# A change to a kernel

A Trainium2 kernel in Tile for eight cores. Each change is traced through the code before it is run; then its result is given, and at the end why.

## The inputs

From the reference program:

~~~python
kernel_name = 'mk_flamingo_gated_d1_seqx_r4_00dab9'
~~~

The reference program's inputs, by name, type and shape, before any split over the cores:

~~~text
x: bfloat16 [4, 512, 512]
ctx_512: bfloat16 [4, 512, 128]
g_xattn: bfloat16 [1]
g_ffn: bfloat16 [1]
L0_xattn_Wq: bfloat16 [512, 512]
L0_xattn_Wkv_expand: bfloat16 [1024, 128]
L0_xattn_Wout: bfloat16 [512, 512]
L0_ffn_w_gating: bfloat16 [2, 512, 2048]
L0_ffn_w_linear: bfloat16 [2048, 512]
~~~

## The kernel

This version passes the check below.

~~~python
import numpy as np
import ml_dtypes
import concourse.tile as tile
import concourse.bass as bass
from concourse import mybir
from concourse.masks import make_identity
from concourse.libnrt import ArmIdentity
from concourse.kernels.custom_comms.operand import get_peer_info
ALL = ("core_a", "core_b", "hbm")
BF = mybir.dt.bfloat16
F32 = mybir.dt.float32
U16 = mybir.dt.uint16
I32 = mybir.dt.int32
ALU = mybir.AluOpType
ACT = mybir.ActivationFunctionType
POOL = mybir.EngineType.Pool
SCALE = float(1.0 / np.sqrt(np.float32(32.0)))
EPS = 1e-5
MIN16 = 1.5 * 2.0 ** -6
def input_shard_spec():
    return {
        "x": (("core_a", "core_b"), None, None),
        "ctx_512": (("core_a", "core_b"), None, None),
        "L0_ffn_w_gating": (None, None, ALL),
        "L0_ffn_w_linear": (ALL, None),
    }
def quant_bf16(nc, tmp, out, in_, shape, tag):
    t = tmp.tile([128] + shape, U16, name="qt" + tag)
    m = tmp.tile([128] + shape, BF, name="qm" + tag)
    r = tmp.tile([128] + shape, BF, name="qr" + tag)
    nc.vector.tensor_scalar(out=t[:], in0=in_.bitcast(U16), scalar1=0x7F80, scalar2=0x40,
                            op0=ALU.bitwise_and, op1=ALU.bitwise_or)
    nc.vector.tensor_scalar(out=m[:], in0=t[:].bitcast(BF), scalar1=MIN16, scalar2=16.0,
                            op0=ALU.max, op1=ALU.mult)
    nc.vector.tensor_tensor(out=r[:], in0=in_, in1=m[:], op=ALU.add)
    nc.vector.tensor_tensor(out=out, in0=r[:], in1=m[:], op=ALU.subtract)
def kernel(tc, ins, outs):
    nc = tc.nc
    x, ctx = ins["x"], ins["ctx_512"]
    wq, wkv, wout = ins["L0_xattn_Wq"], ins["L0_xattn_Wkv_expand"], ins["L0_xattn_Wout"]
    wg, wl = ins["L0_ffn_w_gating"], ins["L0_ffn_w_linear"]
    gx, gf = ins["g_xattn"], ins["g_ffn"]
    out = outs[0]
    groups = [list(range(8))]
    pid = nc.sync.partition_id()
    par = nc.sync.snap(pid % 2)
    tri = (np.arange(128)[:, None] <= (2 * np.arange(64)[None, :] + np.arange(2)[:, None, None]))
    mask_d = nc.inline_tensor(np.concatenate([tri, tri], axis=2).astype(ml_dtypes.bfloat16), name="mask_tri")
    with (
        tc.sbuf_pool(name="const", bufs=1) as const,
        tc.sbuf_pool(name="work", bufs=2) as work,
        tc.sbuf_pool(name="qtmp", bufs=2) as qtmp,
        tc.sbuf_pool(name="ffn", bufs=3) as ffn,
        tc.psum_pool(name="ps_t", bufs=2) as ps_t,
        tc.psum_pool(name="ps_a", bufs=2) as ps_a,
        tc.psum_pool(name="ps_s", bufs=2) as ps_s,
        tc.manual_schedule(engines={mybir.EngineType.PE, mybir.EngineType.Activation, mybir.EngineType.DVE}),
    ):
        ctx_sb = const.tile([128, 4, 128], BF, name="ctx_sb")
        nc.scalar.dma_start(out=ctx_sb[:], in_=ctx[0].rearrange("(p k) f -> p k f", p=128))
        wkv_sb = const.tile([128, 8, 128], BF, name="wkv_sb")
        nc.scalar.dma_start(out=wkv_sb[:], in_=wkv.rearrange("(p k) f -> p k f", p=128))
        x_sb = const.tile([128, 2, 512], BF, name="x_sb")
        xv = x[0].rearrange("(b p two) d -> p b two d", p=128, two=2)
        nc.sync.dma_start(out=x_sb[:], in_=xv[:, :, bass.ds(par, 1), :].rearrange("p b o d -> p b (o d)"))
        wq_sb = const.tile([128, 4, 512], BF, name="wq_sb")
        nc.sync.dma_start(out=wq_sb[:], in_=wq.rearrange("(k p) f -> p k f", p=128))
        wg_sb = const.tile([128, 2, 4, 256], BF, name="wg_sb")
        for g in range(2):
            nc.sync.dma_start(out=wg_sb[:, g], in_=wg[g].rearrange("(k p) f -> p k f", p=128))
        mask = const.tile([128, 128], BF, name="mask")
        nc.sync.dma_start(out=mask[:], in_=mask_d[bass.ds(par, 1)].rearrange("o p c -> p (o c)"))
        wout_sb = const.tile([128, 4, 512], BF, name="wout_sb")
        nc.sync.dma_start(out=wout_sb[:], in_=wout.rearrange("(k p) f -> p k f", p=128))
        wl_sb = const.tile([128, 2, 512], BF, name="wl_sb")
        nc.sync.dma_start(out=wl_sb[:], in_=wl.rearrange("(k p) f -> p k f", p=128))
        g_sb = const.tile([128, 2], BF, name="g_sb")
        nc.sync.dma_start(out=g_sb[:, 0:1], in_=gx.rearrange("(o a) -> o a", o=1).to_broadcast((128, 1)))
        nc.sync.dma_start(out=g_sb[:, 1:2], in_=gf.rearrange("(o a) -> o a", o=1).to_broadcast((128, 1)))
        warm = const.tile([128, 512], BF, name="warm")
        nc.vector.memset(warm[:], 0.0)
        neghalf = const.tile([128, 1], F32, name="neghalf")
        nc.gpsimd.memset(neghalf[:], -0.5)
        ident = const.tile([128, 128], BF, name="ident")
        make_identity(nc, ident[:])
        qpad = const.tile([128, 4, 4, 256], BF, name="qpad")
        for g in range(4):
            nc.gpsimd.memset(qpad[:, g].bitcast(F32), 0.0)
        v1 = const.tile([128, 4, 16, 33], BF, name="v1")
        nc.gpsimd.memset(v1[:, :, :, 32:33], 1.0)
        P = [const.tile([128, 16, 256], BF, name="P0"), const.tile([128, 16, 512], BF, name="P1")]
        for b in range(2):
            nc.gpsimd.memset(P[b][:, :, 0:64].bitcast(F32), 0.0)
        warm_e = const.tile([128, 1], F32, name="warm_e")
        nc.scalar.activation(out=warm_e[:], in_=warm[:, 0:1], func=ACT.Exp)
        th = const.tile([128, 2], F32, name="th")
        pw = ps_a.tile([128, 512], F32, name="pa")
        for i in range(7):
            nc.tensor.matmul(pw[:], lhsT=warm[:, 0:128], rhs=warm[:], start=True, stop=True)
        def transposes(srcs):
            pt = ps_t.tile([128, 1024], BF, name="pt")
            for i, s in enumerate(srcs):
                nc.tensor.transpose(pt[:, i * 128:(i + 1) * 128], s, ident[:])
            return pt
        def layernorm_stats(src, name):
            st = work.tile([128, 6], F32, name=name + "st")
            mv = work.tile([128, 2], F32, name=name + "mv")
            rstd = work.tile([128, 1], F32, name=name + "rs")
            nc.vector.bn_stats(out=st[:], in_=src)
            nc.vector.bn_aggr(out=mv[:], in_=st[:])
            ve = work.tile([128, 1], F32, name=name + "ve")
            nc.vector.tensor_scalar(out=ve[:], in0=mv[:, 1:2], scalar1=EPS, scalar2=None, op0=ALU.add)
            nc.gpsimd.tensor_tensor(out=rstd[:], in0=ve[:], in1=neghalf[:], op=ALU.pow)
            return mv[:, 0:1], rstd[:]
        kT = const.tile([128, 4, 512], BF, name="kT")
        wqT = const.tile([128, 4, 512], BF, name="wqT")
        woutT = const.tile([128, 4, 512], BF, name="woutT")
        xnT = const.tile([128, 4, 256], BF, name="xnT")
        ctxT = const.tile([128, 512], BF, name="ctxT")
        wkvT = const.tile([128, 1024], BF, name="wkvT")
        def kproj(g):
            pk = ps_a.tile([128, 512], F32, name="pa")
            nc.tensor.matmul(pk[:], lhsT=wkvT[:, g * 128:(g + 1) * 128], rhs=ctxT[:], start=True, stop=True)
            nc.scalar.copy(out=kT[:, g, :], in_=pk[:])
        def vproj(k):
            pv = ps_a.tile([128, 512], F32, name="pa")
            nc.tensor.matmul(pv[:], lhsT=ctxT[:, k * 128:(k + 1) * 128], rhs=wkvT[:, 512:1024], start=True, stop=True)
            nc.scalar.copy(out=v1[:, k, :, 0:32], in_=pv[:].rearrange("p (h d) -> p h d", d=32))
        def wT(dst, src, i, copy):
            pt = transposes([src[:, o, (i + j) * 128:(i + j + 1) * 128] for j in range(2) for o in range(4)])
            copy(out=dst[:, i:i + 2, :].rearrange("p i o -> p (i o)"), in_=pt[:])
        def qproj(g):
            pq = ps_a.tile([128, 512], F32, name="pa")
            for i in range(4):
                nc.tensor.matmul(pq[:, :256], lhsT=wqT[:, i, g * 128:(g + 1) * 128], rhs=xnT[:, i, :],
                                 start=(i == 0), stop=(i == 3))
            qT = work.tile([128, 256], BF, name="qT")
            nc.scalar.copy(out=qT[:], in_=pq[:, :256])
            for h in range(4):
                rows = slice(32 * h, 32 * h + 32)
                nc.vector.tensor_copy(out=qpad[rows, g, h, :], in_=qT[rows, :])
        def mask_mul(dst, n):
            nc.vector.tensor_tensor(out=dst[:, :, 64:192], in0=dst[:, :, 64:192],
                                    in1=mask[:].unsqueeze(1).to_broadcast((128, n, 128)), op=ALU.mult)
        def scores0(g):
            s = ps_s.tile([128, 1024], F32, name="s")
            for h in range(4):
                o = (h // 2) * 512 + (h % 2) * 192
                nc.tensor.matmul(s[:, o:o + 64], lhsT=kT[:, g, 128:256], rhs=qpad[:, g, h, 64:128],
                                 start=True, stop=True)
                nc.tensor.matmul(s[:, o + 64:o + 192], lhsT=kT[:, g, 0:128], rhs=qpad[:, g, h, 0:128],
                                 start=True, stop=True)
            dst = P[0][:, 4 * g:4 * g + 4]
            nc.scalar.activation(
                out=dst[:, :, 64:256].rearrange("p (b h) c -> p b h c", b=2),
                in_=s[:].rearrange("p (b c) -> p b c", b=2)[:, :, :384].rearrange("p b (h c) -> p b h c", h=2),
                func=ACT.Exp, scale=SCALE)
        def mask0(g):
            mask_mul(P[0][:, 4 * g:4 * g + 4], 4)
        def scores1(i):
            g, hp = i // 2, i % 2
            s = ps_s.tile([128, 1024], F32, name="s")
            for j in range(2):
                h, o = 2 * hp + j, 512 * j
                for kb, c, q0, n in ((3, 0, 192, 64), (2, 64, 128, 128), (1, 192, 128, 128), (0, 320, 128, 128)):
                    nc.tensor.matmul(s[:, o + c:o + c + n], lhsT=kT[:, g, kb * 128:(kb + 1) * 128],
                                     rhs=qpad[:, g, h, q0:q0 + n], start=True, stop=True)
            nc.scalar.activation(out=P[1][:, 2 * i:2 * i + 2, 64:512],
                                 in_=s[:].rearrange("p (b c) -> p b c", b=2)[:, :, :448], func=ACT.Exp, scale=SCALE)
        def mask1(i):
            mask_mul(P[1][:, 2 * i:2 * i + 2], 2)
        at = [const.tile([128, 16, 32], BF, name=f"at{b}") for b in range(2)]
        rec = const.tile([128, 2, 16], F32, name="rec")
        def av(b, half):
            n = 2 * b + 2
            po = ps_a.tile([128, 512], F32, name="pa")
            pov = po[:, :264].rearrange("p (h c) -> p h c", c=33)
            for h8 in range(8):
                hh = half * 8 + h8
                for j in range(n):
                    nc.tensor.matmul(pov[:, h8, :], lhsT=P[b][:, hh, j * 128:(j + 1) * 128],
                                     rhs=v1[:, n - 1 - j, hh, :], start=(j == 0), stop=(j == n - 1))
            rc = rec[:, b, half * 8:half * 8 + 8]
            nc.vector.reciprocal(out=rc.unsqueeze(2), in_=pov[:, :, 32:33])
            nc.vector.tensor_tensor(out=at[b][:, half * 8:half * 8 + 8, :], in0=pov[:, :, 0:32],
                                    in1=rc.unsqueeze(2).to_broadcast((128, 8, 32)), op=ALU.mult)
        attnT = const.tile([128, 2, 512], BF, name="attnT")
        x1 = const.tile([128, 2, 512], F32, name="x1")
        xqT = const.tile([128, 2, 512], BF, name="xqT")
        xqs = {}
        def at_transpose(b):
            atf = at[b][:].rearrange("p h d -> p (h d)")
            pt = transposes([atf[:, i * 128:(i + 1) * 128] for i in range(4)])
            nc.vector.tensor_copy(out=attnT[:, b, :], in_=pt[:, :512])
        def outproj(b):
            pa = ps_a.tile([128, 512], F32, name="pa")
            for i in range(4):
                nc.tensor.matmul(pa[:], lhsT=attnT[:, b, i * 128:(i + 1) * 128], rhs=woutT[:, i, :],
                                 start=(i == 0), stop=(i == 3))
            nc.vector.scalar_tensor_tensor(out=x1[:, b, :], in0=pa[:], scalar=th[:, 0:1], in1=x_sb[:, b, :],
                                           op0=ALU.mult, op1=ALU.add)
            xqs[b] = layernorm_stats(x1[:, b, :], "l2")
        def round_x(b):
            mean, rstd = xqs[b]
            xn = work.tile([128, 512], F32, name="xn2")
            nc.vector.tensor_scalar(out=xn[:], in0=x1[:, b, :], scalar1=mean, scalar2=rstd,
                                    op0=ALU.subtract, op1=ALU.mult)
            t = work.tile([128, 512], I32, name="x2t")
            nc.vector.tensor_scalar(out=t[:], in0=xn[:].bitcast(I32), scalar1=0x7F800000, scalar2=0x00400000,
                                    op0=ALU.bitwise_and, op1=ALU.bitwise_or)
            m = work.tile([128, 512], F32, name="x2m")
            nc.vector.tensor_scalar(out=m[:], in0=t[:].bitcast(F32), scalar1=MIN16, scalar2=2.0 ** 20,
                                    op0=ALU.max, op1=ALU.mult)
            r = work.tile([128, 512], F32, name="x2r")
            nc.vector.tensor_tensor(out=r[:], in0=xn[:], in1=m[:], op=ALU.add)
            xq = work.tile([128, 512], BF, name="xq")
            nc.vector.tensor_tensor(out=xq[:], in0=r[:], in1=m[:], op=ALU.subtract)
            xqs[b] = xq
        def xq_transpose(b):
            xq = xqs[b]
            pt = transposes([xq[:, i * 128:(i + 1) * 128] for i in range(4)])
            nc.vector.tensor_copy(out=xqT[:, b, :], in_=pt[:, :512])
        wgq = [const.tile([128, 2, 4, 128], BF, name=f"wgq{h}") for h in range(2)]
        wlq = const.tile([128, 1024], BF, name="wlq")
        wga = [const.tile([128, 8, 1024], BF, name=f"wga{h}") for h in range(2)]
        wla = const.tile([128, 8, 1024], BF, name="wla")
        def quant_wg(h, g):
            quant_bf16(nc, qtmp, wgq[h][:, g], wg_sb[:, g, :, h * 128:(h + 1) * 128], [4, 128], "w")
        def quant_wl(i):
            quant_bf16(nc, qtmp, wlq[:, i * 512:(i + 1) * 512].rearrange("p (k f) -> p k f", k=4),
                       wl_sb[:, i, :].rearrange("p (k f) -> p k f", k=4), [4, 128], "w")
        pt = transposes([ctx_sb[:, k, :] for k in range(4)])
        nc.scalar.copy(out=ctxT[:].rearrange("f (p k) -> f p k", k=4),
                       in_=pt[:, :512].rearrange("f (k p) -> f p k", k=4))
        pt = transposes([wkv_sb[:, k, :] for k in range(8)])
        nc.scalar.copy(out=wkvT[:].rearrange("f (p k) -> f p k", k=8),
                       in_=pt[:].rearrange("f (k p) -> f p k", k=8))
        kproj(0)
        kproj(1)
        stats = [layernorm_stats(x_sb[:, b, :], "l1") for b in range(2)]
        xns = []
        for b in range(2):
            xn = work.tile([128, 512], BF, name="xn")
            nc.vector.tensor_scalar(out=xn[:], in0=x_sb[:, b, :], scalar1=stats[b][0], scalar2=stats[b][1],
                                    op0=ALU.subtract, op1=ALU.mult)
            xns.append(xn)
        for b in range(2):
            pt = transposes([xns[b][:, i * 128:(i + 1) * 128] for i in range(4)])
            nc.vector.tensor_copy(out=xnT[:, :, b * 128:(b + 1) * 128],
                                  in_=pt[:, :512].rearrange("p (i c) -> p i c", i=4))
        kproj(2)
        kproj(3)
        wT(wqT, wq_sb, 0, nc.vector.tensor_copy)
        wT(wqT, wq_sb, 2, nc.scalar.copy)
        vproj(0)
        vproj(1)
        qproj(0)
        quant_wg(0, 0)
        qproj(1)
        scores0(0)
        qproj(2)
        mask0(0)
        scores0(1)
        qproj(3)
        quant_wg(0, 1)
        mask0(1)
        scores0(2)
        vproj(2)
        vproj(3)
        scores0(3)
        mask0(2)
        wT(woutT, wout_sb, 0, nc.vector.tensor_copy)
        mask0(3)
        wT(woutT, wout_sb, 2, nc.vector.tensor_copy)
        av(0, 0)
        scores1(0)
        quant_wg(1, 0)
        av(0, 1)
        nc.scalar.activation(out=th[:], in_=g_sb[:], func=ACT.Tanh)
        scores1(1)
        at_transpose(0)
        mask1(0)
        outproj(0)
        mask1(1)
        scores1(2)
        quant_wg(1, 1)
        scores1(3)
        round_x(0)
        mask1(2)
        mask1(3)
        scores1(4)
        scores1(5)
        xq_transpose(0)
        av(1, 0)
        scores1(6)
        scores1(7)
        mask1(4)
        mask1(5)
        mask1(6)
        mask1(7)
        quant_wl(0)
        quant_wl(1)
        with tc.collective(replica_groups=groups, shared_outs=[wga[0][:], wga[1][:], wla[:]], sems=3) as cc:
            srcs = [wgq[0][:].rearrange("p g k f -> p (g k f)"), wgq[1][:].rearrange("p g k f -> p (g k f)"), wlq[:]]
            dsts = [wga[0], wga[1], wla]
            incs = []
            for i in range(3):
                incs.append(cc.remote_dma_broadcast_einops(dsts[i][:], srcs[i], remote_sem=cc.sems[i],
                                                           repeat="R p f -> S p R f"))
            for i in range(3):
                cc.wait_inc(cc.sems[i], incs[i], acquire=[dsts[i][:]])
        aq = [const.tile([128, 16, 128], BF, name=f"aq{b}") for b in range(2)]
        class Gate:
            def __init__(self, b, u):
                self.b, self.h, self.rr = b, u // 2, u % 2
                self.s = ps_s.tile([128, 1024], F32, name="s")
            def mm(self, *js):
                for j in js:
                    w = wga[self.h][:, 4 * self.rr + j, :].rearrange("p (g k f) -> p g k f", g=2, k=4)
                    for g in range(2):
                        o = g * 512 + j * 128
                        for k in range(4):
                            nc.tensor.matmul(self.s[:, o:o + 128], lhsT=w[:, g, k, :],
                                             rhs=xqT[:, self.b, k * 128:(k + 1) * 128],
                                             start=(k == 0), stop=(k == 3))
                return self
            def gelu(self):
                ge = work.tile([128, 512], BF, name="ge")
                nc.scalar.activation(out=ge[:], in_=self.s[:, 0:512], func=ACT.Gelu_apprx_tanh)
                self.a = ffn.tile([128, 512], BF, name="a")
                nc.vector.tensor_tensor(out=self.a[:], in0=self.s[:, 512:1024], in1=ge[:], op=ALU.mult)
                return self
            def quant(self):
                c = 8 * self.h + 4 * self.rr
                quant_bf16(nc, qtmp, aq[self.b][:, c:c + 4, :].rearrange("p c t -> p (c t)"), self.a[:], [512], "a")
        o_sb = [const.tile([128, 512], BF, name=f"o{b}") for b in range(2)]
        def down(b, c0, n):
            py = ps_a.tile([128, 512], F32, name="pa")
            for c in range(16):
                h, r = c // 8, c % 8
                nc.tensor.matmul(py[:, :n], lhsT=aq[b][:, c, :],
                                 rhs=wla[:, r, h * 512 + c0:h * 512 + c0 + n], start=(c == 0), stop=(c == 15))
            nc.vector.scalar_tensor_tensor(out=o_sb[b][:, c0:c0 + n], in0=py[:, :n], scalar=th[:, 1:2],
                                           in1=x1[:, b, c0:c0 + n], op0=ALU.mult, op1=ALU.add)
        u0 = Gate(0, 0).mm(0)
        av(1, 1)
        u0.mm(1)
        at_transpose(1)
        u0.mm(2, 3)
        outproj(1)
        u0.gelu()
        u1 = Gate(0, 1).mm(0, 1, 2, 3).gelu()
        round_x(1)
        u0.quant()
        u1.quant()
        u2 = Gate(0, 2).mm(0, 1)
        xq_transpose(1)
        u2.mm(2, 3).gelu().quant()
        Gate(0, 3).mm(0, 1, 2, 3).gelu().quant()
        for u in range(4):
            Gate(1, u).mm(0, 1, 2, 3).gelu().quant()
        PIECES = [(0, 0, 512), (1, 0, 256), (1, 256, 256)]
        for b, c0, n in PIECES:
            down(b, c0, n)
        recv = [const.tile([128, 4, 2, n], BF, name=f"recv{i}") for i, (b, c0, n) in enumerate(PIECES)]
        outv = out.rearrange("b (k p two) d -> p b k two d", p=128, two=2)
        with tc.collective(replica_groups=groups, shared_outs=[r[:] for r in recv], sems=len(PIECES)) as cc:
            for i, (b, c0, n) in enumerate(PIECES):
                for arm in tc.SwitchCoreId([POOL], n=128):
                    rank = arm.logical % 8
                    dst = next(a for a in map(lambda k: ArmIdentity(k, n=128), range(128))
                               if a.logical == arm.logical - rank)
                    if rank == 0:
                        if i == 0:
                            cc.wait_entry_barrier(synchronizes=[r[:] for r in recv])
                        total = 0
                        for k in range(128):
                            a = ArmIdentity(k, n=128)
                            if a.logical // 8 == arm.logical // 8 and a.logical != arm.logical:
                                total += get_peer_info(a.pa, arm.pa).peer_dma_mask.bit_count()
                        cc.wait_inc(cc.sems[i], total, acquire=[recv[i][:]])
                    else:
                        info = get_peer_info(arm.pa, dst.pa)
                        cc.remote_dma(recv[i][:, rank // 2, rank % 2, :], o_sb[b][:, c0:c0 + n],
                                      remote_sem=cc.sems[i], pid=dst.pa.pnc, routing_id=dst.pa.rid,
                                      dma_engine_mask=info.peer_dma_mask)
                cs = slice(c0, c0 + n)
                with tc.If(pid == 0):
                    nc.sync.dma_start(out=outv[:, 0, b, 0, cs], in_=o_sb[b][:, cs])
                    nc.sync.dma_start(out=outv[:, 0, b, 1, cs], in_=recv[i][:, 0, 1, :])
                    for bb in range(1, 4):
                        nc.sync.dma_start(out=outv[:, bb, b, :, cs], in_=recv[i][:, bb, :, :])
~~~

## The check

Each version is built for the chip and then run in the instruction-level simulator with its race detector on. The run must end, and the outputs must be finite and agree with the reference within bounds. A version can fail by a data race, a semaphore race, a deadlock, NaN or inf, wrong values, a read of memory that it has not written, or a refusal by the build. The simulator fills memory that was never written with NaN and refuses most reads of bytes that still belong to an earlier tile. Tile gives a tile its slot at its first write; tiles of one tag take their slots in the order in which the code first writes them, while other ready work may be reordered; a deadlock over slots is found when the kernel is built.

## Change 1, to the kernel above

~~~diff
--- before.py
+++ after.py
@@ -51,6 +51,7 @@
         tc.sbuf_pool(name="work", bufs=2) as work,
         tc.sbuf_pool(name="qtmp", bufs=2) as qtmp,
         tc.sbuf_pool(name="ffn", bufs=3) as ffn,
+        tc.sbuf_pool(name="qts", bufs=4) as qts,
         tc.psum_pool(name="ps_t", bufs=2) as ps_t,
         tc.psum_pool(name="ps_a", bufs=2) as ps_a,
         tc.psum_pool(name="ps_s", bufs=2) as ps_s,
@@ -64,7 +65,8 @@
         xv = x[0].rearrange("(b p two) d -> p b two d", p=128, two=2)
         nc.sync.dma_start(out=x_sb[:], in_=xv[:, :, bass.ds(par, 1), :].rearrange("p b o d -> p b (o d)"))
         wq_sb = const.tile([128, 4, 512], BF, name="wq_sb")
-        nc.sync.dma_start(out=wq_sb[:], in_=wq.rearrange("(k p) f -> p k f", p=128))
+        for k in range(0, 4, 2):
+            nc.sync.dma_start(out=wq_sb[:, k:k + 2], in_=wq.rearrange("(k p) f -> p k f", p=128)[:, k:k + 2])
         wg_sb = const.tile([128, 2, 4, 256], BF, name="wg_sb")
         for g in range(2):
             nc.sync.dma_start(out=wg_sb[:, g], in_=wg[g].rearrange("(k p) f -> p k f", p=128))
@@ -126,7 +128,10 @@
             pv = ps_a.tile([128, 512], F32, name="pa")
             nc.tensor.matmul(pv[:], lhsT=ctxT[:, k * 128:(k + 1) * 128], rhs=wkvT[:, 512:1024], start=True, stop=True)
             nc.scalar.copy(out=v1[:, k, :, 0:32], in_=pv[:].rearrange("p (h d) -> p h d", d=32))
-        def wT(dst, src, i, copy):
+        def wT(dst, src, g, copy):
+            pt = transposes([src[:, g, i * 128:(i + 1) * 128] for i in range(4)])
+            copy(out=dst[:, :, g * 128:(g + 1) * 128], in_=pt[:, :512].rearrange("p (i o) -> p i o", i=4))
+        def wT2(dst, src, i, copy):
             pt = transposes([src[:, o, (i + j) * 128:(i + j + 1) * 128] for j in range(2) for o in range(4)])
             copy(out=dst[:, i:i + 2, :].rearrange("p i o -> p (i o)"), in_=pt[:])
         def qproj(g):
@@ -134,8 +139,10 @@
             for i in range(4):
                 nc.tensor.matmul(pq[:, :256], lhsT=wqT[:, i, g * 128:(g + 1) * 128], rhs=xnT[:, i, :],
                                  start=(i == 0), stop=(i == 3))
-            qT = work.tile([128, 256], BF, name="qT")
+            qT = qts.tile([128, 256], BF, name="qT")
             nc.scalar.copy(out=qT[:], in_=pq[:, :256])
+            return qT
+        def qpads(g, qT):
             for h in range(4):
                 rows = slice(32 * h, 32 * h + 32)
                 nc.vector.tensor_copy(out=qpad[rows, g, h, :], in_=qT[rows, :])
@@ -188,33 +195,42 @@
         x1 = const.tile([128, 2, 512], F32, name="x1")
         xqT = const.tile([128, 2, 512], BF, name="xqT")
         xqs = {}
-        def at_transpose(b):
+        def at_transpose(b, half):
             atf = at[b][:].rearrange("p h d -> p (h d)")
-            pt = transposes([atf[:, i * 128:(i + 1) * 128] for i in range(4)])
-            nc.vector.tensor_copy(out=attnT[:, b, :], in_=pt[:, :512])
-        def outproj(b):
-            pa = ps_a.tile([128, 512], F32, name="pa")
-            for i in range(4):
-                nc.tensor.matmul(pa[:], lhsT=attnT[:, b, i * 128:(i + 1) * 128], rhs=woutT[:, i, :],
-                                 start=(i == 0), stop=(i == 3))
-            nc.vector.scalar_tensor_tensor(out=x1[:, b, :], in0=pa[:], scalar=th[:, 0:1], in1=x_sb[:, b, :],
-                                           op0=ALU.mult, op1=ALU.add)
-            xqs[b] = layernorm_stats(x1[:, b, :], "l2")
+            pt = transposes([atf[:, i * 128:(i + 1) * 128] for i in (2 * half, 2 * half + 1)])
+            nc.vector.tensor_copy(out=attnT[:, b, half * 256:half * 256 + 256], in_=pt[:, :256])
+        pas = {}
+        def outproj(b, half):
+            if half == 0:
+                pas[b] = ps_a.tile([128, 512], F32, name="pa")
+            for i in (2 * half, 2 * half + 1):
+                nc.tensor.matmul(pas[b][:], lhsT=attnT[:, b, i * 128:(i + 1) * 128],
+                                 rhs=woutT[:, i, :], start=(i == 0), stop=(i == 3))
+            if half == 1:
+                nc.vector.scalar_tensor_tensor(out=x1[:, b, :], in0=pas[b][:], scalar=th[:, 0:1],
+                                               in1=x_sb[:, b, :], op0=ALU.mult, op1=ALU.add)
+                xqs[b] = layernorm_stats(x1[:, b, :], "l2")
         def round_x(b):
             mean, rstd = xqs[b]
             xn = work.tile([128, 512], F32, name="xn2")
-            nc.vector.tensor_scalar(out=xn[:], in0=x1[:, b, :], scalar1=mean, scalar2=rstd,
-                                    op0=ALU.subtract, op1=ALU.mult)
             t = work.tile([128, 512], I32, name="x2t")
-            nc.vector.tensor_scalar(out=t[:], in0=xn[:].bitcast(I32), scalar1=0x7F800000, scalar2=0x00400000,
-                                    op0=ALU.bitwise_and, op1=ALU.bitwise_or)
             m = work.tile([128, 512], F32, name="x2m")
-            nc.vector.tensor_scalar(out=m[:], in0=t[:].bitcast(F32), scalar1=MIN16, scalar2=2.0 ** 20,
-                                    op0=ALU.max, op1=ALU.mult)
             r = work.tile([128, 512], F32, name="x2r")
-            nc.vector.tensor_tensor(out=r[:], in0=xn[:], in1=m[:], op=ALU.add)
             xq = work.tile([128, 512], BF, name="xq")
-            nc.vector.tensor_tensor(out=xq[:], in0=r[:], in1=m[:], op=ALU.subtract)
+            H = [slice(0, 256), slice(256, 512)]
+            for cs in H:
+                nc.vector.tensor_scalar(out=xn[:, cs], in0=x1[:, b, cs], scalar1=mean, scalar2=rstd,
+                                        op0=ALU.subtract, op1=ALU.mult)
+            for cs in H:
+                nc.vector.tensor_scalar(out=t[:, cs], in0=xn[:, cs].bitcast(I32), scalar1=0x7F800000,
+                                        scalar2=0x00400000, op0=ALU.bitwise_and, op1=ALU.bitwise_or)
+            for cs in H:
+                nc.vector.tensor_scalar(out=m[:, cs], in0=t[:, cs].bitcast(F32), scalar1=MIN16, scalar2=2.0 ** 20,
+                                        op0=ALU.max, op1=ALU.mult)
+            for cs in H:
+                nc.vector.tensor_tensor(out=r[:, cs], in0=xn[:, cs], in1=m[:, cs], op=ALU.add)
+            for cs in H:
+                nc.vector.tensor_tensor(out=xq[:, cs], in0=r[:, cs], in1=m[:, cs], op=ALU.subtract)
             xqs[b] = xq
         def xq_transpose(b):
             xq = xqs[b]
@@ -230,11 +246,12 @@
             quant_bf16(nc, qtmp, wlq[:, i * 512:(i + 1) * 512].rearrange("p (k f) -> p k f", k=4),
                        wl_sb[:, i, :].rearrange("p (k f) -> p k f", k=4), [4, 128], "w")
         pt = transposes([ctx_sb[:, k, :] for k in range(4)])
-        nc.scalar.copy(out=ctxT[:].rearrange("f (p k) -> f p k", k=4),
-                       in_=pt[:, :512].rearrange("f (k p) -> f p k", k=4))
+        nc.vector.tensor_copy(out=ctxT[:].rearrange("f (p k) -> f p k", k=4),
+                              in_=pt[:, :512].rearrange("f (k p) -> f p k", k=4))
         pt = transposes([wkv_sb[:, k, :] for k in range(8)])
-        nc.scalar.copy(out=wkvT[:].rearrange("f (p k) -> f p k", k=8),
-                       in_=pt[:].rearrange("f (k p) -> f p k", k=8))
+        wkvTv = wkvT[:].rearrange("f (p k) -> f p k", k=8)
+        ptv = pt[:].rearrange("f (k p) -> f p k", k=8)
+        nc.scalar.copy(out=wkvTv[:, 0:64, :], in_=ptv[:, 0:64, :])
         kproj(0)
         kproj(1)
         stats = [layernorm_stats(x_sb[:, b, :], "l1") for b in range(2)]
@@ -244,56 +261,67 @@
             nc.vector.tensor_scalar(out=xn[:], in0=x_sb[:, b, :], scalar1=stats[b][0], scalar2=stats[b][1],
                                     op0=ALU.subtract, op1=ALU.mult)
             xns.append(xn)
-        for b in range(2):
+        def xn_transpose(b):
             pt = transposes([xns[b][:, i * 128:(i + 1) * 128] for i in range(4)])
             nc.vector.tensor_copy(out=xnT[:, :, b * 128:(b + 1) * 128],
                                   in_=pt[:, :512].rearrange("p (i c) -> p i c", i=4))
+        nc.scalar.copy(out=wkvTv[:, 64:128, :], in_=ptv[:, 64:128, :])
+        xn_transpose(0)
         kproj(2)
+        wT(wqT, wq_sb, 0, nc.scalar.copy)
+        xn_transpose(1)
         kproj(3)
-        wT(wqT, wq_sb, 0, nc.vector.tensor_copy)
+        wT(wqT, wq_sb, 1, nc.vector.tensor_copy)
+        qt0 = qproj(0)
+        quant_wg(0, 0)
         wT(wqT, wq_sb, 2, nc.scalar.copy)
+        qt1 = qproj(1)
+        qpads(0, qt0)
+        wT(wqT, wq_sb, 3, nc.vector.tensor_copy)
+        qt2 = qproj(2)
+        scores0(0)
+        qpads(1, qt1)
+        qt3 = qproj(3)
+        scores0(1)
+        quant_wg(0, 1)
         vproj(0)
+        qpads(2, qt2)
+        mask0(0)
+        scores0(2)
         vproj(1)
-        qproj(0)
-        quant_wg(0, 0)
-        qproj(1)
-        scores0(0)
-        qproj(2)
-        mask0(0)
-        scores0(1)
-        qproj(3)
-        quant_wg(0, 1)
+        qpads(3, qt3)
         mask0(1)
-        scores0(2)
+        scores0(3)
+        wT2(woutT, wout_sb, 0, nc.vector.tensor_copy)
+        av(0, 0)
+        mask0(2)
+        scores1(0)
+        wT2(woutT, wout_sb, 2, nc.vector.tensor_copy)
+        at_transpose(0, 0)
+        nc.scalar.activation(out=th[:], in_=g_sb[:], func=ACT.Tanh)
+        scores1(1)
+        mask0(3)
+        av(0, 1)
+        outproj(0, 0)
+        scores1(2)
+        quant_wg(1, 0)
+        scores1(3)
+        at_transpose(0, 1)
+        outproj(0, 1)
+        scores1(4)
+        mask1(0)
+        mask1(1)
+        mask1(2)
+        round_x(0)
+        scores1(5)
+        mask1(3)
         vproj(2)
         vproj(3)
-        scores0(3)
-        mask0(2)
-        wT(woutT, wout_sb, 0, nc.vector.tensor_copy)
-        mask0(3)
-        wT(woutT, wout_sb, 2, nc.vector.tensor_copy)
-        av(0, 0)
-        scores1(0)
-        quant_wg(1, 0)
-        av(0, 1)
-        nc.scalar.activation(out=th[:], in_=g_sb[:], func=ACT.Tanh)
-        scores1(1)
-        at_transpose(0)
-        mask1(0)
-        outproj(0)
-        mask1(1)
-        scores1(2)
-        quant_wg(1, 1)
-        scores1(3)
-        round_x(0)
-        mask1(2)
-        mask1(3)
-        scores1(4)
-        scores1(5)
-        xq_transpose(0)
         av(1, 0)
         scores1(6)
         scores1(7)
+        xq_transpose(0)
+        quant_wg(1, 1)
         mask1(4)
         mask1(5)
         mask1(6)
@@ -345,9 +373,11 @@
         u0 = Gate(0, 0).mm(0)
         av(1, 1)
         u0.mm(1)
-        at_transpose(1)
+        at_transpose(1, 0)
+        at_transpose(1, 1)
         u0.mm(2, 3)
-        outproj(1)
+        outproj(1, 0)
+        outproj(1, 1)
         u0.gelu()
         u1 = Gate(0, 1).mm(0, 1, 2, 3).gelu()
         round_x(1)
~~~

### Trace

1. Hunks in order.
   - New pool `qts`, bufs=4.
   - `wq_sb` load split into two DMAs of two k blocks each.
   - `wT` now fills one 128-column block g for all four i. The old body is renamed `wT2`.
   - `qT` moves from `work` to `qts`, and the copies into `qpad` become `qpads(g, qT)`.
   - `at_transpose` and `outproj` are halved; `pas[b]` (tag `pa`) stays open between the halves.
   - `round_x` runs on two column slices.
   - The `ctxT` copy goes to VectorE. The `wkvT` copy is split at p=64, with the second part later.
   - The sequence of projections, scores, masks and av is reordered. The late calls for b=1 are split.

2. Space, in bytes per partition.
   - Inputs through `ident` 21056; `qpad` 8192, `v1` 4224, P 24576, `warm_e` and `th` 64: 58112.
   - `kT`, `wqT`, `woutT` 12288, `xnT` 2048, `ctxT` 1024, `wkvT` 2048: 75520.
   - `at` 2048, `rec` 128, `attnT` 2048, `x1` 4096, `xqT` 2048, `wgq` 4096, `wlq` 2048: 92032.
   - `wga` 32768, `wla` 16384, `aq` 8192, `o_sb` 2048, `recv` 16384: 167808.
   - `work` without `qT`: (11264 + 256) x 2 = 23040. `qtmp` 12288, `ffn` 3072: 206208.
   - `qts` 4 x 512 = 2048: 208256.
   - The Trainium skill's SBUF page gives about 208 KiB usable, so about 4,600 bytes remain. The net growth is 1024. PSUM is unchanged: 2 + 2 + 4 = 8 banks.

3. `wq_sb` DMAs: k=0 writes blocks 0,1 and k=2 writes blocks 2,3. All four are covered, and source and destination are both [128, 2, 512].

4. Does the new `wT` give the same layout? For g=1, `src[:, 1, i*128:...]` is transposed into `pt[:, i*128:...]`, then copied to `dst[:, i, 128:256]`. The old form put the transpose of `src[:, o, i block]` at `dst[:, i, o*128...]`, which matches. `qproj(g)` reads `wqT[:, i, g*128:(g+1)*128]`, exactly block g. The order is wT 0, wT 1, qproj 0, wT 2, qproj 1, wT 3, qproj 2, qproj 3, so every block precedes its reader. `xnT` needs both b, and both `xn_transpose` calls precede `qproj(0)`.

5. Split `wkvT`: could `kproj` read unwritten columns? In "f (p k)" with k=8, p 0..63 is columns 0..511. `kproj(3)` reads 384:512, the highest. `vproj` reads 512:1024, and the second copy precedes `vproj(0)`. Covered.

6. Does the late copy collide with reuse of the `pt` slot? Tiles: ctx slot 0, wkv slot 1, `xn_transpose(0)` slot 0, `wT` 0 slot 1. Slot 1 is next written after `nc.scalar.copy(out=wkvTv[:, 64:128, :]...)` in code, so the release lies behind it. ScalarE order is wkv low, kproj 0, kproj 1, wkv high, kproj 2, wT 0. TensorE reaches wT 0 after kproj 2, and each of its waits points to an earlier line. While ScalarE reads slot 1, TensorE writes slot 0, another bank.

7. The `ctxT` copy on VectorE reads bf16 from PSUM and writes bf16 to SBUF, both legal. Ahead of it on VectorE stands the `warm` memset, which does not depend on it. `kproj(0)` then waits for VectorE and ScalarE, neither of which waits for it.

8. `pa` slots early: `pw` 0, kproj 0 slot 1, kproj 1 slot 0, kproj 2 slot 1 after kproj 0's copy, kproj 3 slot 0. Each copy is in the same function as its matmul, so it stands before the tile two later. `qproj` keeps its copy inside as well.

9. `qT` lifetime: qt1 is made before `qpads(0, qt0)`, and qt2 and qt3 are open before later reads. Four tiles exist in all and four slots, so none is reused. `qpads` keeps `rows` equal on both sides. qpads 0 precedes scores0(0), qpads 1 scores0(1), qpads 2 scores0(2), qpads 3 scores0(3). Every `scores1` comes after all four. kT 3 is written well before scores0(3).

10. Masks against av on P[0]. `av(0, 0)` reads heads 0..7, groups 0 and 1: mask0(0) and mask0(1) are both before it. `av(0, 1)` reads groups 2 and 3: mask0(2) follows `av(0, 0)`, and mask0(3) stands right before `av(0, 1)`. mask0(2) writes heads 8..11, disjoint from `av(0, 0)`'s reads.

11. P[1]: `av(1, 0)` reads heads 0..7, from scores1(0..3). Masks 0,1,2 and then 3 precede it. Masks 4..7 precede `av(1, 1)`. For v1, `av(0, ...)` uses k=1,0, written by vproj 0 and 1. `av(1, 0)` uses 3..0; vproj 2 and 3 stand directly before it. The ones column comes from the whole-tile memset.

12. Half `at_transpose`: half 0 takes i=0,1, columns 0:256, heads 0..7, written by `av(0, 0)`. Half 1 takes 256:512, after `av(0, 1)`. Only `pt[:, :256]` is written and only that is read, so no stale column enters. Destinations are 0:256 and 256:512 of `attnT`.

13. `outproj(0, 0)` needs `woutT[:, 0]` and `[:, 1]`, from `wT2(woutT, wout_sb, 0, ...)`; half 1 needs 2 and 3. Both fills come first.

14. Can the open `pas[0]` group be damaged or block a slot? Between its halves stand scores1(2), quant, scores1(3) and `at_transpose(0, 1)`: tags `s` and `pt` only, no `pa`. The PSUM page of the skill confines a start matmul's clear to its own 2 KiB bank, so the `s` and `pt` starts leave `pas[0]`'s bits alone. i=2,3 have start false and add. VectorE reads after i=3. vproj(2) takes the other `pa` slot and vproj(3) takes this one, after that read. For b=1 the halves adjoin, with only `pa` tile `pas[1]` open.

15. `th`: Tanh is issued before `outproj(0, 1)`, the first reader of column 0. The l2 statistics are made there, before `round_x(0)`.

16. `round_x` halves: for cs 0:256 and 256:512, xn, t, m, r and xq are each filled at exactly the slice later read. Bitcasts keep 4-byte width. The arithmetic is elementwise, so values are the same. `xq` of b=0 is read by `xq_transpose(0)` long before `round_x(1)`, and there are two slots.

17. `quant_wg(1, 1)` moved after `xq_transpose(0)`, still before the collective that sends `wgq[1]`. `wg_sb` was loaded early. The `qtmp` tags are used within one call each.

18. Back-to-back VectorE dependences, such as second-half writes next to their readers, carry the semaphores the framework generates. PE, Activation and DVE keep code order, and every wait found points backward, which leaves no cycle.

19. Weighing: no fault appears. The riskiest new access is the partial sum in `pas[0]` across other matmuls, closed by `start=(i == 0)` and the lack of any `pa` tile between the halves. Next is the deferred wkv read, closed by its place before the next slot-1 transpose. The forecast is that the check is met.

Verdict before the run: it passes the check (chance of passing: 91 in 100).

### Result

The version passed the check.

## Why change 1 passed

A near version read memory that it had not written, or went out of bounds:

~~~text
concourse.bass_interp.WorkerFailure: Worker process crashed during simulation: 1 (exit code 1), 2 (exit code 1), 3 (exit code 1), 4 (exit code 1), 5 (exit code 1), 6 (exit code 1), 7 (exit code 1), 8 (exit code 1)
Worker 1 raised RuntimeError: Attempt to read data for sbuf tensor v1_157 (id: 19) accessed memory that's partially uninitialized
(The other workers' errors are in this exception's `raised`, and on stderr.)
~~~

From that version to this one:

~~~diff
--- before.py
+++ after.py
@@ -203,24 +203,12 @@
         def outproj(b, half):
             if half == 0:
-                pas[b] = [ps_a.tile([128, 512], F32, name="pa") for _ in range(2)]
-                xqs[b] = work.tile([128, 2, 6], F32, name="l2st")
-            for c in range(2):
-                for i in (2 * half, 2 * half + 1):
-                    nc.tensor.matmul(pas[b][c][:, :256], lhsT=attnT[:, b, i * 128:(i + 1) * 128],
-                                     rhs=woutT[:, i, c * 256:c * 256 + 256], start=(i == 0), stop=(i == 3))
-                if half == 1:
-                    cs = slice(c * 256, c * 256 + 256)
-                    nc.vector.scalar_tensor_tensor(out=x1[:, b, cs], in0=pas[b][c][:, :256], scalar=th[:, 0:1],
-                                                   in1=x_sb[:, b, cs], op0=ALU.mult, op1=ALU.add)
+                pas[b] = ps_a.tile([128, 512], F32, name="pa")
+            for i in (2 * half, 2 * half + 1):
+                nc.tensor.matmul(pas[b][:], lhsT=attnT[:, b, i * 128:(i + 1) * 128],
+                                 rhs=woutT[:, i, :], start=(i == 0), stop=(i == 3))
             if half == 1:
-                for c in range(2):
-                    nc.vector.bn_stats(out=xqs[b][:, c, :], in_=x1[:, b, c * 256:c * 256 + 256])
-                mv = work.tile([128, 2], F32, name="l2mv")
-                ve = work.tile([128, 1], F32, name="l2ve")
-                rstd = work.tile([128, 1], F32, name="l2rs")
-                nc.vector.bn_aggr(out=mv[:], in_=xqs[b][:].rearrange("p c s -> p (c s)"))
-                nc.vector.tensor_scalar(out=ve[:], in0=mv[:, 1:2], scalar1=EPS, scalar2=None, op0=ALU.add)
-                nc.gpsimd.tensor_tensor(out=rstd[:], in0=ve[:], in1=neghalf[:], op=ALU.pow)
-                xqs[b] = mv[:, 0:1], rstd[:]
+                nc.vector.scalar_tensor_tensor(out=x1[:, b, :], in0=pas[b][:], scalar=th[:, 0:1],
+                                               in1=x_sb[:, b, :], op0=ALU.mult, op1=ALU.add)
+                xqs[b] = layernorm_stats(x1[:, b, :], "l2")
         def round_x(b):
             mean, rstd = xqs[b]
@@ -328,9 +316,9 @@
         scores1(5)
         mask1(3)
+        vproj(2)
+        vproj(3)
         av(1, 0)
         scores1(6)
         scores1(7)
-        vproj(2)
-        vproj(3)
         xq_transpose(0)
         quant_wg(1, 1)
~~~

The change moves `vproj(2)` and `vproj(3)` from before `scores0(3)` to a place far down the list. `av(1, 0)` has n = 4 and reads `v1[:, n - 1 - j, hh, :]`, so k = 3, 2, 1, 0. Columns 0:32 of k = 3 and 2 come only from those two calls; the Pool memset fills only `32:33`. What keeps this right is that `vproj(2)` and `vproj(3)` stand directly before `av(1, 0)`.

The near version had them after `scores1(7)`, behind `av(1, 0)`. Its run stopped with a read of `v1_157` that is "partially uninitialized", which fits a ones column present and values absent. The message names the tensor, not the instruction, but the code leaves only `av(1, 0)` as the reader: `v1` is read in `av` alone, `av(0, half)` has n = 2 and needs only k = 1 and 0, already written, and `av(1, 1)` stands after the two calls in both versions.

The deciding rule comes from the check's text and the message: most reads of bytes nobody has yet written are refused, this matmul's read of `v1` among them. Tile orders conflicting accesses as the code traces them, so a later write does not serve an earlier read.

The other differing lines, two `pa` tiles and statistics taken in two column halves in `outproj`, do not touch `v1`.

On a chip. No chip run of this version is shown, and a pass in the simulator leaves that open.

The trace in hindsight. The forecast was right. Step 11 decided it: k = 3..0 for `av(1, 0)`, with "vproj 2 and 3 stand directly before it". The closing step ranked `pas[0]` and the deferred `wkvT` copy as riskiest and left this place out of the ranking, though step 11 had closed it. Recounted: 208256 bytes in SBUF with about 4,600 left, 8 PSUM banks, four `qT` tiles on four slots, and no `pa` tile between the halves of `outproj(0, ...)`. One sentence of step 11 is false: it takes the ones column from a "whole-tile memset", but `nc.gpsimd.memset(v1[:, :, :, 32:33], 1.0)` writes only column 32 of each head, for all k. The forecast does not suffer, because the `vproj` calls write columns 0:32 before each reader. The other steps hold. The pass settles for the checker the doubts on space, on the open accumulation group and on the late read of the `wkv_sb` transpose. Step 2 leans on the usable size of about 208 KiB.

To carry over. When a schedule change moves the calls that fill blocks of a shared tile, list for each consumer the block indices its loop reads, and check that every producing call stands earlier in the code; a memset of one column does not cover the rest.
